# A change to a kernel

A Trainium2 kernel in raw Bass. Each change is traced through the code before it is run; then its result is given, and at the end why.

## The inputs

The reference program's inputs, by name, type and shape:

~~~text
x: float32 [8, 128, 256]
fside_S2_0: float32 [128]
ctx_2048: float32 [8, 128, 256]
mask_SxS2_bc0: bool [128, 128]
mask_BxS2_bk0: bool [8, 128]
L0_attn_Wq: float32 [256, 256]
L0_attn_Wk: float32 [256, 256]
L0_attn_Wv: float32 [256, 256]
L0_attn_Wo: float32 [256, 256]
L0_attn_bo: float32 [256]
L0_xattn_k: float32 [16, 256]
L0_ffn_shared_w1: float32 [2, 256, 176]
L0_ffn_shared_b1: float32 [2, 176]
L0_ffn_shared_w2: float32 [2, 176, 256]
L0_ffn_shared_b2: float32 [2, 256]
L0_ffn_routed_w1: float32 [16, 256, 176]
L0_ffn_routed_b1: float32 [16, 176]
L0_ffn_routed_w2: float32 [16, 176, 256]
L0_ffn_routed_b2: float32 [16, 256]
L0_ffn_centroids: float32 [16, 256]
L0_ffn_bias: float32 [16]
L1_attn_Wq: float32 [256, 256]
L1_attn_bq: float32 [256]
L1_attn_Wk: float32 [256, 256]
L1_attn_bk: float32 [256]
L1_attn_Wv: float32 [256, 256]
L1_attn_bv: float32 [256]
L1_attn_Wo: float32 [256, 256]
L1_attn_bo: float32 [256]
L1_xattn_Wq: float32 [256, 256]
L1_xattn_bq: float32 [256]
L1_xattn_Wk: float32 [64, 256]
L1_xattn_bk: float32 [64]
L1_xattn_Wv: float32 [64, 256]
L1_xattn_bv: float32 [64]
L1_xattn_Wo: float32 [256, 256]
L1_xattn_bo: float32 [256]
L1_ffn_router_w: float32 [32, 256]
L1_ffn_e_bias: float32 [32]
L1_ffn_W_gate: float32 [32, 256, 128]
L1_ffn_W_up: float32 [32, 256, 128]
L1_ffn_W_down: float32 [32, 128, 256]
L1_ffn_shared_gate: float32 [256, 256]
L1_ffn_shared_up: float32 [256, 256]
L1_ffn_shared_down: float32 [256, 256]
~~~

## The kernel

This version passes the check below. Parts that the changes do not touch are left out, as marked.

~~~python
from contextlib import ExitStack
import concourse.bass as bass
from concourse import mybir
from concourse.alu_op_type import AluOpType as ALU
ACT = mybir.ActivationFunctionType
AX = mybir.AxisListType
F32 = mybir.dt.float32
BF16 = mybir.dt.bfloat16
F16 = mybir.dt.float16
U8 = mybir.dt.uint8
U16 = mybir.dt.uint16
P = 128
B = 8
D = 256
DC = D // P
T = B * P
# ... lines 17 to 19 left out
HF = 512
NH = T // HF
CH, CI = 16, 8
NS, NR, FF, KR = 2, 16, 176, 4
NE0 = NS + NR
F0 = NE0 * FF
NB0 = -(-F0 // P)
# ... lines 27 to 33 stand in the diff
SC = SLOTS // P
SCALE1 = 2.5
ESPAN = [(0, 11), (11, 22), (22, 32)]
# ... lines 37 to 40 left out
def decoder_kernel(nc, A, out):
    ctx = ExitStack()
    with ctx:
        def sb(name, shape, dt=F32):
            return ctx.enter_context(nc.sbuf_tensor(name, shape, dt))
        sems = {}
        def S(name):
            if name not in sems:
                sems[name] = ctx.enter_context(nc.semaphore(name))
            return sems[name]
        X = sb("X", [P, B, D])
# ... lines 52 to 57 left out
        WTs = [sb(f"WT{i}", [P, 4, DC, D]) for i in range(2)]
# ... lines 59 to 63 left out
        before = sb("before", [P, P], BF16)
        onesb = sb("onesb", [P, P], BF16)
        slot_iota = sb("slot_iota", [P, CAP])
# ... lines 67 to 81 left out
        mx = sb("mx", [P, 4, 8], BF16)
# ... lines 83 to 106 left out
        attT = R2[:, 15488:15488 + 2 * D].rearrange("p (n c t) -> p n c t", n=2, c=DC)
# ... lines 108 to 143 left out
        Pm = R2[:, 0:B * SLOTS // 2].bitcast(F16).rearrange("p (b s) -> p b s", b=B)
# ... lines 145 to 148 left out
        w3 = R2[:, 15408:15408 + B * 48].bitcast(F16).rearrange("p (b e) -> p b e", b=B)
# ... lines 150 to 156 left out
        vl1 = wr0[:, 1344:1600].rearrange("p (b e) -> p b e", b=B)
# ... lines 158 to 182 left out
        t2 = pb1[:, 320:448].rearrange("p (g a) -> p g a", a=2)
        sel1 = pb1[:, 448:704].rearrange("p (b e) -> p b e", b=B)
        selb1 = pb1[:, 704:832].bitcast(BF16).rearrange("p (b e) -> p b e", b=B)
# ... lines 186 to 195 left out
        PS = ctx.enter_context(nc.psum_tensor("PS", [P, 8, 512], F32))
        def bank(i, n=512, parts=P):
            return PS[0:parts, i, 0:n]
        g_scr = nc.dram_tensor("g_scr", (NE0, T), F32, kind="Internal").ap()
        qk_scr = [nc.dram_tensor(f"qk_scr{i}", (4, D, T), F16, kind="Internal").ap() for i in range(3)]
        SELF0 = dict(n="a0", pair=pair0, LM=LMs, H=16, dv=16, upb=2, wt=0, sc=0.25, qb=0, vb=None, ob=0, KS=KSa)
        SELF1 = dict(n="a1", pair=pair1, LM=LMs, H=16, dv=16, upb=2, wt=1, sc=0.25, qb=1, vb=1, ob=2, KS=KSb)
        CROSS = dict(n="ax", LM=LMs, H=32, dv=8, upb=4, wt=0, sc=float(8.0 ** -0.5), qb=2, vb=3, ob=4, KS=KSx)
        ATTENTIONS = [SELF0, SELF1, CROSS]
        def past(c, event):
            total = 0
            for a in ATTENTIONS[:ATTENTIONS.index(c)]:
                units = a["upb"] * B
                total += {"qk_ps": 2 * 4, "qk_hi": 2 * 4, "qk": 2 * 4, "stacked": 16 * 12, "parked": 16 * 2,
                          "s": units, "st": units, "pv": units, "nT": units, "t1": units, "att": units,
                          "lm": 2 * units, "mx": 2 * units, "exp": 2 * units}.get(event, B)
            return total
        FIRST = [(SELF0, 0)]
        SECOND = [(SELF1, 0), (CROSS, CROSS_FROM)]
        def units_of(c):
            return c["upb"] * B
        def steps(run, more):
            c, start = run[-1]
            return range(start + units_of(c) + more)
        def unit_at(run, t, lag):
            for c, start in run:
                u = t - start - lag
                if 0 <= u < units_of(c):
                    return c, u
            return None, None
        def batch_at(run, t, lag):
            c, u = unit_at(run, t, lag)
# ... lines 228 to 239 stand in the diff
                return [(4 * (4 * gh + j) + 2 * rp + k, 32 * (2 * rp + k), 24, 4 * gh + j)
                        for k in range(2) for j in range(4)]
            return [(8 * (u % 2) + 2 * j + k, 64 * k, 48, 4 * (u % 2) + j) for k in range(2) for j in range(4)]
        def mask_of(c, b):
            return xmask[:, b, :] if c is CROSS else causal[:, :]
        def first_products(c, half):
            return (1, 0) if c["n"] == "a1" and half == 0 else (0, 1)
# ... lines 247 to 271 left out
        UNITS = ([(blk, half) for blk in range(NB0 - TAIL) for half in range(NH)]
                 + [(blk, half) for half in range(NH) for blk in range(NB0 - TAIL, NB0)])
        N0 = len(UNITS)
        HALF_DONE = [max(i for i in range(N0) if UNITS[i][1] == half) for half in range(NH)]
# ... lines 276 to 292 left out
        def _(sp):
            def load(dst, src, sem, **kw):
                sp.dma_start(dst, src, **kw).then_inc(S(sem), 16)
# ... lines 296 to 298 left out
            def stack_rows(scr, to, parts, c, ts, sem):
# ... lines 300 to 302 left out
                for tile in range(tiles):
                    for term, part in enumerate(parts):
# ... lines 305 to 309 left out
                        sp.dma_start(to[row:row + dv, :, ts], src).then_inc(S(sem), 16)
            def stack(c):
                scr = qk_scr[ATTENTIONS.index(c)]
                for half in range(NH):
                    ts = slice(half * HF, (half + 1) * HF)
                    for n, w in enumerate(first_products(c, half)):
                        sp.wait_ge(S("att_qk_hi"), past(c, "qk_hi") + 4 * half + 2 * (n + 1))
                        sp.wait_ge(S("att_qk"), past(c, "qk") + 4 * half + 2 * (n + 1))
# ... lines 318 to 324 stand in the diff
            load(Toe[:, :, :], A["toe"], "toe_loaded")
            load(CT[:, :, :], A["ctx"], "ctx_loaded")
            load(WTs[1][:, :, :, :], A["wt_a1"], "w_a1")
            sp.wait_ge(S("att_st"), 2 * B)
            load(W1[:, :, :], A["w1"], "w_e0")
            load(W2[:, :, :], A["w2"], "w_e0")
            load(b2cat[:, :], A["b2"], "b_e0")
            load(m8[:, :], A["masks"], "b_ax")
            for half in range(NH):
                ts = slice(half * HF, (half + 1) * HF)
                sp.wait_ge(S("g0T"), half + 1)
                sp.dma_start(g_scr[:, ts], g0T[:, ts]).then_inc(S("g_parked"), 16)
            sp.wait_ge(S("g_parked"), 16 * NH)
            def gates(n):
                i = GATED[n]
                ts = slice(UNITS[i][1] * HF, (UNITS[i][1] + 1) * HF)
                if n >= 4:
                    sp.wait_ge(S("hg"), n - 3)
                for e, lo, hi in gate_rows(i):
                    sp.dma_start(grow[lo:hi, n % 4, :],
                                 g_scr[e:e + 1, ts].broadcast_to([hi - lo, HF])).then_inc(S(f"grow{n % 4}"), 16)
            for n in range(4):
                gates(n)
            sp.wait_ge(S("kx_lo"), NH)
            for part in range(2):
                sp.dma_start(qk_scr[2][2 + part, 0:64, :], kx[:, part, :]).then_inc(S("kx_parked"), 16)
            sp.wait_ge(S("att_proj"), B)
            load(WTs[0][:, :, :, :], A["wt_ax"], "w_ax")
            for n in range(4, len(GATED)):
                gates(n)
            stack(SELF1)
            sp.wait_ge(S("w16_hi"), 2 * NB0)
            sp.wait_ge(S("w16_lo"), 2 * NB0)
            sp.wait_ge(S("kx_parked"), 32)
            for half in range(NH):
                stack_rows(qk_scr[2], KSx, (2, 3, 2), CROSS, slice(half * HF, (half + 1) * HF), f"kx_stacked{half}")
# ... lines 361 to 369 stand in the diff
                sp.wait_ge(S("qx_lo"), 2 * (q + 1))
                for part in range(2):
                    sp.dma_start(qk_scr[2][part, :, ts].rearrange("(c p) t -> p c t", p=P),
                                 qx[:, part, :, ts]).then_inc(S("qx_parked"), 16)
# ... lines 374 to 379 stand in the diff
            experts(10, 12)
            experts(12, 16)
            sp.wait_ge(S("gather_ps"), 1)
            experts(16, 20)
            for gr in range(NGR):
                if gr + 5 < NGR:
                    sp.wait_ge(S("y_ps"), gr + 1)
                    experts(GE * (gr + 5), GE * (gr + 6))
                sp.wait_ge(S("yp"), gr + 1)
                for p in PIECES:
                    if p[0] // GE == gr and p[0] % 4 != 3:
                        sp.dma_start(*dense(p)).then_inc(S(f"yd{gr}"), 16)
            for b in range(B):
                sp.wait_ge(S("x_updated"), 5 * B + b + 1)
                sp.dma_start(out[:, b, :], X[:, b, :]).then_inc(S("stored"), 16)
            sp.wait_ge(S("stored"), 16 * B)
        @block.gpsimd
        def _(pool):
            chain = [0]
            def link(ins):
                chain[0] += 1
                ins.then_inc(S("pool_chain"), 1)
                pool.wait_ge(S("pool_chain"), chain[0])
# ... lines 403 to 416 left out
            g.affine_select(out=ident[:, :], in_=ident[:, :], compare_op=ALU.not_equal, fill=1.0, base=0,
                            pattern=[[-1, P]], channel_multiplier=1).then_inc(S("const"), 1)
            def add_row(c, stage, b):
                pool.wait_ge(S("rows"), 16)
                pool.wait_ge(S("ln_done"), stage * B + b + 1)
                g.tensor_tensor(X[:, b, :], X[:, b, :], bbc[:, c["ob"], :], ALU.add).then_inc(S("x_biased"), 1)
            def low_part(stage, b):
                pool.wait_ge(S("xh_hi"), split_before(stage) + b + 1)
                g.tensor_tensor(high_low(stage, b, 1), xn[:, b, :], high_low(stage, b, 0),
                                ALU.subtract).then_inc(S("xh_lo"), 1)
            def weights_low(sem, n, lo, w, hi):
# ... lines 428 to 439 stand in the diff
                            pool.wait_ge(S("xmask"), 2)
                        else:
                            pool.wait_ge(S("const"), 4)
                        n = number(c, u)
                        if n >= 3:
                            pool.wait_ge(S("att_st"), n - 2)
                        for k in range(2):
                            pool.wait_ge(S("att_mx"), 2 * n + k + 1)
                            g.tensor_tensor(LMs[:, n % 3, 4 * k:4 * k + 4, :],
# ... lines 449 to 463 stand in the diff
            g.affine_select(out=identb[:, :], in_=identb[:, :], compare_op=ALU.not_equal, fill=1.0, base=0,
                            pattern=[[-1, P]], channel_multiplier=1).then_inc(S("const"), 1)
            pool.wait_ge(S("const"), 1)
            g.tensor_scalar(negidb[:, :], ident[:, :], -1.0, None, ALU.mult).then_inc(S("const"), 1)
            link(g.memset(causal[:, :], 0.0))
            g.affine_select(out=causal[:, :], in_=causal[:, :], compare_op=ALU.is_ge, fill=NEG, base=0,
                            pattern=[[-1, P]], channel_multiplier=1).then_inc(S("const"), 1)
            pool.wait_ge(S("const"), 1)
            g.tensor_copy(identh[:, :], ident[:, :]).then_inc(S("const"), 1)
            band(chgroup, chgroup[:, :].rearrange("p (a i) -> p a i", a=CH), 0, CI - 1,
                 [[-CI, CH], [0, CI]]).then_inc(S("const"), 1)
            link(g.memset(onesb[:, :], 1.0))
            g.affine_select(out=before[:, :], in_=onesb[:, :], compare_op=ALU.is_ge, fill=0.0, base=-1,
                            pattern=[[1, P]], channel_multiplier=-1).then_inc(S("const"), 1)
            g.iota(slot_iota[:, :], pattern=[[1, CAP]], base=-1000, channel_multiplier=0,
                   allow_small_or_imprecise_dtypes=True).then_inc(S("const"), 1)
# ... lines 480 to 484 left out
            for h in range(CH):
                if h >= 2:
                    pool.wait_ge(S("conv_done"), 2 * (h - 1))
                for m in range(DC):
                    v = xnT[:, m, :].rearrange("p (b c) -> p b c", b=B)[:, :, h * CI:(h + 1) * CI]
                    k = ctxT[:, m, :].rearrange("p (b c) -> p b c", b=B)[:, :, h * CI:(h + 1) * CI]
                    g.tensor_tensor(kv[:, h % 2, m, :].rearrange("p (b j i) -> p b j i", b=B, j=CI),
                                    v.unsqueeze(2).broadcast_to([P, B, CI, CI]),
                                    k.unsqueeze(3).broadcast_to([P, B, CI, CI]),
                                    ALU.mult).then_inc(S("kv_ready"), 1)
                if h % 2 == 0:
# ... lines 496 to 498 left out
                    g.tensor_tensor(ub[:, b, :], ub[:, b, :], CT[:, b, :], ALU.mult).then_inc(S("ub"), 1)
            for b in range(B):
                pool.wait_ge(S("wb_ready"), b + 1)
                g.tensor_tensor(X[:, b, :], X[:, b, :], wb[:, b, :], ALU.add).then_inc(S("x_skip"), 1)
# ... lines 503 to 546 left out
        def _(act):
            s = nc.scalar
            chain = [0]
            def link(ins):
                chain[0] += 1
                ins.then_inc(S("act_chain"), 1)
                act.wait_ge(S("act_chain"), chain[0])
            def xnt(stage, b):
                act.wait_ge(S("xnT_ps"), stage * B + b + 1)
                if stage >= 2:
                    s.activation(xnT16[:, :, :, b * P:(b + 1) * P],
                                 turned(stage, b).bitcast(F16).rearrange("p (n c t) -> p n c t", n=2, c=DC),
                                 ACT.Copy).then_inc(S("xnT_ready"), 1)
                    return
                s.activation(xnT[:, :, b * P:(b + 1) * P], turned(stage, b).rearrange("p (c t) -> p c t", c=DC),
                             ACT.Copy).then_inc(S("xnT_ready"), 1)
            def high_part(stage, b):
# ... lines 564 to 567 left out
                s.activation(high_low(stage, b, 0), xn[:, b, :], ACT.Copy).then_inc(S("xh_hi"), 1)
            def weights_high(sem, hi, w):
                s.activation(hi, w, ACT.Copy).then_inc(S(sem + "_hi"), 1)
            def prepare(c, stage):
                act.wait_ge(S("small"), 16)
                i = 0
                for half in range(NH):
                    for b in range(4 * half, 4 * half + 4):
                        xnt(stage, b)
                    for w in first_products(c, half):
                        for cc in range(DC):
                            i += 1
                            act.wait_ge(S("att_qk_ps"), past(c, "qk_ps") + i)
                            s.activation(c["pair"][:, 2 * w, cc, half * HF:(half + 1) * HF], bank(2 * w + cc), ACT.Identity,
                                         bias=bcol[:, c["qb"], 2 * w + cc:2 * w + cc + 1]).then_inc(S("att_qk_hi"), 1)
# ... lines 583 to 585 left out
            def cross_keys():
                for half in range(NH):
# ... lines 588 to 590 left out
            def cross_queries(q, cc):
                act.wait_ge(S("qx_ps"), DC * q + cc + 1)
                s.activation(qx[:, 0, cc, q * 256:(q + 1) * 256], query_place(q, cc), ACT.Identity,
                             bias=bcol[:, 2, cc:cc + 1]).then_inc(S("qx_hi"), 1)
            def attention(run):
                if run is SECOND:
# ... lines 597 to 603 stand in the diff
                        weights_high("w16ax", W16ax[:, 0], WTs[0][:, 0])
                    if run is SECOND and t - CROSS_FROM in (16, 20):
# ... lines 606 to 611 stand in the diff
                        act.wait_ge(S("att_pv"), n + 1)
                        if n >= 2:
                            act.wait_ge(S("att_t1"), n - 1)
                        w = P if c is CROSS else 2 * P
                        s.activation(nT[:, n % 2, 0:w], bank(5, w), ACT.Copy).then_inc(S("att_nT"), 1)
# ... lines 617 to 631 stand in the diff
                    if c:
                        n = number(c, u)
                        act.wait_ge(S("att_st"), n + 1)
                        if n >= 4:
                            act.wait_ge(S("att_pv"), n - 3)
                        for k in range(2):
# ... lines 638 to 644 stand in the diff
            act.dma_start(small[:, :], A["small"]).then_inc(S("small"), 16)
            act.dma_start(bbc[:, :, :], A["rows"]).then_inc(S("rows"), 16)
            prepare(SELF0, 0)
            attention(FIRST)
            for b in range(B):
                act.wait_ge(S("ln_done"), B + b + 1)
                s.activation(ub[:, b, :], xn[:, b, :], ACT.Copy, scale=skip[:, 0:1]).then_inc(S("xn_skip"), 1)
            def up_high(blk):
# ... lines 653 to 655 left out
                s.activation(w1s[blk % RINGW][:, 0, :, 0:m], W1[:, :, blk * P:blk * P + m],
                             ACT.Copy).then_inc(S("w16_hi"), 1)
            def down_high(blk):
                m = block_rows(blk)
                s.activation(w2s[blk % RINGW][0:m, 0, :], W2[0:m, blk, :], ACT.Copy).then_inc(S("w16_hi"), 1)
# ... lines 661 to 771 left out
        def _(dve):
            v = nc.vector
            chain = [0]
            def link(ins):
                chain[0] += 1
                ins.then_inc(S("dve_chain"), 1)
                dve.wait_ge(S("dve_chain"), chain[0])
# ... lines 779 to 783 left out
                v.tensor_tensor(x, x, src, ALU.add).then_inc(S("x_updated"), 1)
# ... lines 785 to 803 left out
            def prepare(c, half_done=None):
# ... lines 805 to 810 left out
                for half in range(NH):
# ... lines 812 to 826 left out
                    for b in range(4 * half, 4 * half + 4):
                        dve.wait_ge(S("att_v_ps"), past(c, "v_ps") + b + 1)
# ... lines 829 to 832 left out
                        else:
                            v.tensor_tensor(to, of, bbc[:, c["vb"], :].rearrange("p (h e) -> p h e", h=16),
                                            ALU.add).then_inc(S("att_v"), 1)
            def cross_keys():
                for half in range(NH):
                    ts = slice(half * HF, (half + 1) * HF)
                    dve.wait_ge(S("kx_hi"), half + 1)
                    v.scalar_tensor_tensor(kx[:, 1, ts], bank(6 + half, parts=64), bcol[0:64, 2, 2:3], kx[:, 0, ts],
                                           ALU.add, ALU.subtract).then_inc(S("kx_lo"), 1)
                dve.wait_ge(S("vx_ps"), 1)
                v.tensor_tensor(VX[:, :, :], bank(3).rearrange("p (b e) -> p b e", b=B),
                                bbc[:, 3, 0:64].unsqueeze(1).broadcast_to([P, B, 64]), ALU.add).then_inc(S("vx"), 1)
            def cross_values(part):
# ... lines 846 to 852 left out
                elif part == 2:
                    dve.wait_ge(S("b_ax"), 16)
                    v.tensor_tensor(xmask[:, :, :], mk8[:, :, :],
                                    mq8[:, :].unsqueeze(1).broadcast_to([P, B, P]), ALU.max).then_inc(S("xmask"), 1)
                else:
                    dve.wait_ge(S("xmask"), 1)
                    v.tensor_scalar(xmask[:, :, :], xmask[:, :, :], NEG, None, ALU.mult).then_inc(S("xmask"), 1)
            def cross_queries(q, cc):
                ts = slice(q * 256, (q + 1) * 256)
                dve.wait_ge(S("qx_hi"), DC * q + cc + 1)
# ... lines 863 to 870 stand in the diff
                        nb = past(c, "t2") + u // upb
                        dve.wait_ge(S("att_t1"), n + 1)
                        r = rec[:, n % 2, :].rearrange("p (j k) -> p j k", j=4)
                        if c is CROSS:
# ... lines 875 to 879 left out
                            to = att[:, nb % 2, u % 2 * P:(u % 2 + 1) * P].rearrange("p (j k d) -> p j k d", j=4, k=2)
                        if u % upb == 0 and nb >= 2:
                            dve.wait_ge(S("att_t2"), nb - 1)
# ... lines 883 to 912 stand in the diff
                        cross_values(t // 2)
            prepare(SELF0)
            attention(FIRST)
            dve.wait_ge(S("ctx_loaded"), 16)
            dve.wait_ge(S("ln_done"), 2 * B)
            def skipped(b):
                dve.wait_ge(S("skip_ps"), b + 1)
                v.tensor_tensor(wb[:, b, :], CT[:, b, :], bank(4 + b % 2, 256), ALU.mult).then_inc(S("wb_ready"), 1)
            for h in range(CH):
                for m in range(DC):
# ... lines 923 to 926 left out
                    v.tensor_tensor(z, bank(i % 4).rearrange("p (b j i) -> p b j i", b=B, j=CI),
                                    x1.unsqueeze(2).broadcast_to([P, B, CI, CI]), ALU.mult).then_inc(S("z"), 1)
                    dve.wait_ge(S("z"), i + 1)
                    v.tensor_reduce(oT[:, m, :].rearrange("p (b c) -> p b c", b=B)[:, :, h * CI:(h + 1) * CI],
                                    z, AX.X, ALU.add).then_inc(S("oT"), 1)
# ... lines 932 to 956 left out
            v.tensor_tensor(gf0[:, :, NS:NE0], gv0, gr0.unsqueeze(2).broadcast_to([P, B, NR]),
                            ALU.mult).then_inc(S("gf0"), 1)
            def gated(i):
                if i in GATED:
# ... lines 961 to 965 left out
                    v.tensor_tensor(hg[0:m, i % 3, :], hid[0:m, i % 4, :], grow[0:m, n % 4, :],
                                    ALU.mult).then_inc(S("hg"), 1)
# ... lines 968 to 975 left out
            def half_done(half):
                dve.wait_ge(S("down0"), HALF_DONE[half] + 1)
                for t in range(4):
                    flat_update(half, t)
            def flat_update(half, t):
                b = 4 * half + t
                dve.wait_ge(S("x_flat"), b + 1)
                update(b, 2, summed(half, t))
            for i in range(N0):
                gated(i)
                if i >= 1:
# ... lines 987 to 997 stand in the diff
            attention(SECOND)
            v.memset(gs1[:, :, NG1:13], NEG)
            link(v.memset(mk1[:, :, E1:36], NEG))
            dve.wait_ge(S("score1"), 1)
            link(v.tensor_tensor(sb1, rs1, ebias[:, :].unsqueeze(1).broadcast_to([P, B, E1]), ALU.add))
            pairs = sb1.rearrange("p b e -> p (b e)").rearrange("p (g a c) -> p g a c", a=2, c=2)
            v.tensor_reduce(big1, pairs, AX.X, ALU.max)
            link(v.tensor_reduce(small1, pairs, AX.X, ALU.min))
            v.tensor_tensor(t1, big1[:, :, 0], big1[:, :, 1], ALU.add)
            link(v.tensor_tensor(t2, big1, small1, ALU.add))
            link(v.tensor_tensor(t2[:, :, 0], t2[:, :, 0], t2[:, :, 1], ALU.max))
# ... lines 1009 to 1018 left out
            link(v.tensor_tensor(mk1[:, :, 0:E1].rearrange("p b (g k) -> p b g k", g=NG1),
                                 sb1.rearrange("p b (g k) -> p b g k", g=NG1),
                                 gmask1.unsqueeze(3).broadcast_to([P, B, NG1, E1 // NG1]), ALU.mult))
            for b in range(B):
                ins = v.max(m81[:, b, :], mk1[:, b, 0:E1])
            link(ins)
            link(v.memset(m81[:, :, K1:8], NEG))
            for b in range(B):
                ins = v.match_replace(out=rp1[:, b, :], in_to_replace=m81[:, b, :], in_values=mk1[:, b, :], imm_value=FAR)
# ... lines 1028 to 1049 stand in the diff
                    link(v.tensor_tensor(gt1, gt1, w3[:, :, part * E1:(part + 1) * E1], ALU.subtract))
            v.memset(su1, 0.0).then_inc(S("w3"), 1)
            link(v.memset(Xp[:, :, SLOTS:SLOTS + 24], 0.0))
            dve.wait_ge(S("gather_ps"), 1)
            for k, (e0, e1) in enumerate(ESPAN):
                v.tensor_copy(Xp[:, 1, e0 * CAP:e1 * CAP], bank(2 * k + 1, (e1 - e0) * CAP)).then_inc(S("Xp1"), 1)
            dve.wait_ge(S("slot_of"), 1)
            for hb in range(2):
# ... lines 1058 to 1063 left out
                v.tensor_reduce(wslot[:, 5 * hb:5 * hb + 5], wprod, AX.XY, ALU.add).then_inc(S("wslot"), 1)
# ... lines 1065 to 1070 left out
            for gr in range(NGR):
# ... lines 1072 to 1074 left out
                v.tensor_tensor(eh[:, gr % 2], esig[:, gr % 2],
                                bank(gr % 2).rearrange("p (a w) -> p a w", a=2)[:, :, I1:2 * I1], ALU.mult).then_inc(S("eh"), 1)
# ... lines 1077 to 1079 left out
            for k in range(SC):
                dve.wait_ge(S("y_hi"), k + 1)
                v.scalar_tensor_tensor(Y2[:, 1, k, :], Yd[:, k, :], wslot[:, k:k + 1],
                                       Y2[:, 0, k, :], ALU.mult, ALU.subtract).then_inc(S("y_lo"), 1)
# ... lines 1084 to 1087 left out
        def _(pe):
            PRODUCTS = ((0, 0), (0, 1), (1, 0))
            def mm(o_, l, r, start, stop):
                return nc.tensor.matmul(o_, l, r, start=start, stop=stop)
# ... lines 1092 to 1098 left out
            def xnt(stage, b):
# ... lines 1100 to 1103 left out
                if stage >= 2:
                    pe.wait_ge(S("xh_hi"), split_before(stage) + b + 1)
                    pe.wait_ge(S("xh_lo"), split_before(stage) + b + 1)
                    o_ = turned(stage, b).bitcast(F16).rearrange("p (n c t) -> p n c t", n=2, c=DC)
# ... lines 1108 to 1121 left out
            def prepare(c, stage):
                WT = WTs[c["wt"]]
                def queries_or_keys(half, w):
                        pe.wait_ge(S("xnT_ready"), stage * B + 4 * half + 4)
                        for cc in range(DC):
                            if half:
                                pe.wait_ge(S("att_qk"), past(c, "qk") + 4)
# ... lines 1129 to 1137 left out
                def values(half):
                    for b in range(4 * half, 4 * half + 4):
                        ring = value_ring(c, half)
                        if b >= ring:
                            pe.wait_ge(S("att_v"), past(c, "v") + b - ring + 1)
# ... lines 1143 to 1153 left out
            def cross_keys():
                pe.wait_ge(S("x_updated"), 2 * B)
                for half in range(NH):
                    for dc in range(DC):
                        ins = mm(bank(6 + half, parts=64), wkv[:, 0, dc, :], ctxT[:, dc, half * HF:(half + 1) * HF], dc == 0, dc == 1)
                    ins.then_inc(S("kx_ps"), 1)
            def cross_values():
                for b in range(B):
                    for dc in range(DC):
                        ins = mm(PS[:, 3, b * 64:(b + 1) * 64], ctxT[:, dc, b * P:(b + 1) * P], wkv[:, 1, dc, :], dc == 0, dc == 1)
                ins.then_inc(S("vx_ps"), 1)
# ... lines 1165 to 1172 stand in the diff
            def attention(run):
                def mask(c, u):
                    upb = c["upb"]
                    b, first = divmod(u, upb)
                    if c is CROSS and first == 0 and b % 2 == 0:
                        pe.wait_ge(S(f"qx_stacked{b // 2}"), 16 * 12)
                    if b % 4 == 0 and first == 0:
                        if c is CROSS:
                            pe.wait_ge(S(f"kx_stacked{b // 4}"), 16 * 12)
                        else:
                            pe.wait_ge(S(f"att_stacked{b // 4}"), past(c, "stacked") + 16 * 12)
# ... lines 1184 to 1189 left out
                    for k in range(2):
                        if n >= 1:
                            pe.wait_ge(S("att_mx"), 2 * n + k - 1)
                        mm(bank(k), identb[:, :], m_.unsqueeze(1).broadcast_to([P, 4, P]), True, False)
                def scores(c, u):
# ... lines 1195 to 1200 left out
                    ins.then_inc(S("att_s"), 1)
                def less_max(c, u):
                    n = number(c, u)
                    for k in range(2):
                        i = 2 * n + k
                        pe.wait_ge(S("att_lm"), i + 1)
# ... lines 1207 to 1220 left out
                def pv(c, u):
                    n = number(c, u)
                    b = u // c["upb"]
                    pe.wait_ge(S("att_exp"), 2 * n + 2)
                    for k in range(2):
                        for j in range(4):
                            h = unit_heads(c, u)[4 * k + j][0]
                            if c is CROSS:
                                w = 256 * b + 16 + 32 * kv_head(c, h) - 16 * k
                                ins = mm(PS[32 * j:32 * j + 32, 5, 0:P], VCz[:, w:w + 32],
                                         PTm[:, n % 4, 4 * k + j, :], k == 0, k == 1)
                            else:
                                ins = mm(PS[32 * j:32 * j + 32, 5, k * P:(k + 1) * P], VS[:, b, h, :],
                                         PTm[:, n % 4, 4 * k + j, :], True, True)
                    ins.then_inc(S("att_pv"), 1)
                c0, _ = run[0]
                pe.wait_ge(S("att_v"), past(c0, "v") + B)
                pe.wait_ge(S("att_qk"), past(c0, "qk") + 8)
                pe.wait_ge(S("const"), 5)
                products = turned_x = updates = transposed = asked = 0
                for t in steps(run, 12):
                    c, u = unit_at(run, t, 0)
# ... lines 1243 to 1248 stand in the diff
                        scores_by_key(c, u)
                    if products:
                        pe.wait_ge(S("att_nT"), products)
                    if turned_x:
                        pe.wait_ge(S("xnT_ready"), turned_x)
# ... lines 1254 to 1260 stand in the diff
                    if run is SECOND:
# ... lines 1262 to 1271 stand in the diff
                        pe.wait_ge(S("att_nT"), n + 1)
                        if n >= 1:
                            pe.wait_ge(S("att_att"), n)
# ... lines 1275 to 1281 stand in the diff
                        if updates:
                            pe.wait_ge(S("x_updated"), updates)
                        for cc in range(DC):
# ... lines 1285 to 1300 stand in the diff
            keep_busy(32)
            turn, queries_or_keys, values = prepare(SELF0, 0)
            for half in range(NH):
                turn(half)
                pe.wait_ge(S("w_a0"), 16)
                for w in first_products(SELF0, half):
                    queries_or_keys(half, w)
                values(half)
            attention(FIRST)
            pe.wait_ge(S("ctxT_loaded"), 16)
            pe.wait_ge(S("small"), 16)
            pe.wait_ge(S("const"), 6)
            pe.wait_ge(S("toe_loaded"), 16)
            for h in range(CH):
# ... lines 1315 to 1323 left out
                if h % 2 == 1:
# ... lines 1325 to 1328 left out
                    mm(bank(4 + b % 2, 256), chgroup[:, :], ub[:, b, :], True, True).then_inc(S("skip_ps"), 1)
            pe.wait_ge(S("oT"), DC * CH)
            pe.wait_ge(S("xnT_ready"), 2 * B)
            for b in range(B):
                if b >= 2:
                    pe.wait_ge(S("x_updated"), B + b - 1)
# ... lines 1335 to 1381 left out
            pe.wait_ge(S("g0T"), NH)
            pe.wait_ge(S("b_e0"), 16)
            turn, queries_or_keys, values = prepare(SELF1, 3)
            for i in range(N0):
                if i + 3 < N0:
                    up(i + 3)
                if i == 1:
                    pe.wait_ge(S("kx_lo"), NH)
# ... lines 1390 to 1397 left out
            pe.wait_ge(S("x_updated"), 3 * B)
            values(0)
            pe.wait_ge(S("att_qk"), past(SELF1, "qk") + 2)
            turn(1)
            for w in first_products(SELF1, 1):
                queries_or_keys(1, w)
            values(1)
            attention(SECOND)
            pe.wait_ge(S("xnT_ready"), 6 * B)
            pe.wait_ge(S("w16r_lo"), 2)
            for b in range(B):
# ... lines 1409 to 1414 stand in the diff
                half, ic = divmod(j, DC)
                ts = slice(half * HF, (half + 1) * HF)
# ... lines 1417 to 1434 stand in the diff
                for part in range(2):
                    for k, (e0, e1) in enumerate(ESPAN):
                        for dc in range(DC):
                            ins = mm(bank(2 * k + dc, (e1 - e0) * CAP), xs[part][:, b, dc * P:(dc + 1) * P],
                                     Pm[:, b, e0 * CAP:e1 * CAP], b == 0 and part == 0, b == B - 1 and part == 1)
            ins.then_inc(S("gather_ps"), 1)
            pe.wait_ge(S("w3"), 1)
            for k in range(SC):
                for b in range(B):
                    ins = mm(PS[:, 6 + k // 5, k % 5 * 96:(k % 5 + 1) * 96], Pm[:, b, k * P:(k + 1) * P], w3[:, b, :],
# ... lines 1445 to 1447 left out
            def turn_onehots(k):
# ... lines 1449 to 1452 left out
                o_ = PS[:, 6 + k % 2, :].bitcast(F16)
# ... lines 1454 to 1504 left out
            for b in range(B):
                o_ = bank(b, D)
# ... lines 1507 to 1512 left out
def lay_out(a):
    import numpy as np
    def wt(*ws):
# ... lines 1516 to 1553 left out
    return dict(
# ... lines 1555 to 1563 left out
        b2=np.concatenate([a["L0_ffn_shared_b2"], a["L0_ffn_routed_b2"]]),
        experts=np.concatenate([gate, up, a["L1_ffn_W_down"].transpose(1, 0, 2)], axis=2))
# ... lines 1566 to 1580 left out
~~~

## The check

Each version is built for the chip and then run in the instruction-level simulator with its race detector on. The run must end, and the outputs must be finite and agree with the reference within bounds. A version can fail by a data race, a semaphore race, a deadlock, NaN or inf, wrong values, a read of memory that it has not written, or a refusal by the build. The simulator fills memory that was never written with NaN and refuses most reads of bytes that still belong to an earlier tile.

## Change 1, to the kernel above

~~~diff
--- before.py
+++ after.py
@@ -27,7 +27,7 @@
 LAST0 = F0 - (NB0 - 1) * P
 E1, I1, NG1, TKG, K1 = 32, 128, 8, 3, 4
 TAIL = 7
-CROSS_FROM = 20
+CROSS_FROM = 18
 RINGW = 8
 CAP = -(-5 * T // (4 * E1))
 SLOTS = E1 * CAP
@@ -228,12 +228,18 @@
             if c and u % c["upb"] == c["upb"] - 1:
                 return c, u // c["upb"]
             return None, None
+        def turned_at(run, t):
+            c, b = batch_at(run, t, 9)
+            if run is FIRST or c is CROSS or (c and b < 2):
+                return c, b
+            c, b = batch_at(run, t, 10)
+            return (c, b) if c is SELF1 and b >= 2 else (None, None)
         def number(c, u):
             return past(c, "s") + u
         STAGE = {"a0": 0, "a1": 3, "ax": 4}
-        QUERIES = {15: [(0, 0)], 16: [(0, 1)], 19: [(1, 0)], 21: [(1, 1)], 23: [(2, 0)], 25: [(2, 1)], 27: [(3, 0)], 29: [(3, 1)]}
+        QUERIES = {13: [(0, 0)], 14: [(0, 1)], 18: [(1, 0)], 20: [(1, 1)], 22: [(2, 0)], 24: [(2, 1)], 26: [(3, 0)], 28: [(3, 1)]}
         def query_place(q, cc):
-            return bank(1, 256) if (q, cc) == (0, 1) else PS[:, 5, 256:512]
+            return PS[:, 5, 256:512]
         def unit_heads(c, u):
             if c is CROSS:
                 gh, rp = divmod(u % 4, 2)
@@ -318,7 +324,6 @@
                         for part in (2 * w, 2 * w + 1):
                             sp.dma_start(scr[part, :, ts].rearrange("(c p) t -> p c t", p=P),
                                          c["pair"][:, part, :, ts]).then_inc(S(f"att_parked{half}{w}"), 16)
-                    for w in first_products(c, half):
                         sp.wait_ge(S(f"att_parked{half}{w}"), past(c, "parked") + 32)
                         stack_rows(scr, (QS, c["KS"])[w], ((0, 0, 1), (2, 3, 2))[w], c, ts, f"att_stacked{half}")
             stack(SELF0)
@@ -361,9 +366,6 @@
             def experts(e0, e1):
                 gr = e0 // GE
                 sp.dma_start(weights_of(e0, e1), A["experts"][:, e0:e1, :]).then_inc(S(f"ew{gr}"), 16)
-            experts(0, 4)
-            experts(4, 8)
-            experts(8, 10)
             for q in range(4):
                 ts = slice(q * 256, (q + 1) * 256)
                 sp.wait_ge(S("qx_hi"), 2 * (q + 1))
@@ -374,6 +376,9 @@
                 sp.wait_ge(S("qx_parked"), 32 * (q + 1))
                 sp.wait_ge(S("att_st"), past(SELF1, "st") + 2 * SELF1["upb"] * (q + 1))
                 stack_rows(qk_scr[2], QS, (0, 0, 1), CROSS, ts, f"qx_stacked{q}")
+            experts(0, 4)
+            experts(4, 8)
+            experts(8, 10)
             sp.wait_ge(S("att_proj"), 2 * B)
             load(WTs[1][:, :, :, :], A["wt_s1"], "w_s1")
             sp.wait_ge(S("att_st"), past(CROSS, "st") + 4 * B)
@@ -428,12 +433,15 @@
                 pool.wait_ge(S(sem + "_hi"), n)
                 g.tensor_tensor(lo, w, hi, ALU.subtract).then_inc(S(sem + "_lo"), 1)
             def attention(run):
-                for t in steps(run, 11):
+                for t in steps(run, 9):
                     if run is SECOND and t == 8:
                         weights_low("w16ax", 1, W16ax[:, 1], WTs[0][:, 0], W16ax[:, 0])
                     if run is SECOND and t - CROSS_FROM in (18, 22):
                         w = (t - CROSS_FROM) // 4 - 4
                         weights_low("w16s1", w + 1, W16s1[:, w, 1], WTs[1][:, w], W16s1[:, w, 0])
+                    c, b = batch_at(run, t, 8)
+                    if c and c is not SELF0:
+                        low_part(STAGE[c["n"]] + 1, b)
                     c, u = unit_at(run, t, 0)
                     if c:
                         if c is CROSS:
@@ -449,15 +457,12 @@
                                             mx[:, n % 4, 4 * k:4 * k + 4].unsqueeze(2).broadcast_to([P, 4, P]),
                                             mask_of(c, u // c["upb"]).unsqueeze(1).broadcast_to([P, 4, P]),
                                             ALU.subtract).then_inc(S("att_lm"), 1)
-                    c, b = batch_at(run, t, 8)
+                    c, b = batch_at(run, t, 6)
                     if c:
                         rstd_of(STAGE[c["n"]] + 1, b)
-                    c, b = batch_at(run, t, 10)
+                    c, b = batch_at(run, t, 8)
                     if c is SELF1:
                         add_row(CROSS, 4, b)
-                    c, b = batch_at(run, t, 10)
-                    if c and c is not SELF0:
-                        low_part(STAGE[c["n"]] + 1, b)
             for b in range(0, B, 4):
                 rstd_of(0, b, 4)
             link(g.memset(identb[:, :], 0.0))
@@ -597,7 +602,7 @@
                     for half in range(NH):
                         for w in range(2):
                             act.wait_ge(S(f"att_parked{half}{w}"), past(SELF1, "parked") + 32)
-                for t in steps(run, 13):
+                for t in steps(run, 12):
                     if run is SECOND and t == 6:
                         act.wait_ge(S("w_ax"), 16)
                         act.wait_ge(S("vc"), 3)
@@ -606,6 +611,14 @@
                         w = (t - CROSS_FROM) // 4 - 4
                         act.wait_ge(S("w_s1"), 16)
                         weights_high("w16s1", W16s1[:, w, 0], WTs[1][:, w])
+                    c, b = batch_at(run, t, 6)
+                    if c:
+                        n = past(c, "t2") + b
+                        act.wait_ge(S("att_t2"), n + 1)
+                        if n >= 2:
+                            act.wait_ge(S("att_proj"), n - 1)
+                        s.activation(attT[:, n % 2, :, :], bank(6, 256).rearrange("p (c t) -> p c t", c=DC),
+                                     ACT.Copy).then_inc(S("att_attT"), 1)
                     c, u = unit_at(run, t, 5)
                     if c:
                         n = number(c, u)
@@ -617,15 +630,7 @@
                     if run is SECOND:
                         for q, cc in QUERIES.get(t - 1, []):
                             cross_queries(q, cc)
-                    c, b = batch_at(run, t, 7)
-                    if c:
-                        n = past(c, "t2") + b
-                        act.wait_ge(S("att_t2"), n + 1)
-                        if n >= 2:
-                            act.wait_ge(S("att_proj"), n - 1)
-                        s.activation(attT[:, n % 2, :, :], bank(6, 256).rearrange("p (c t) -> p c t", c=DC),
-                                     ACT.Copy).then_inc(S("att_attT"), 1)
-                    c, b = batch_at(run, t, 11 if run is FIRST else 12)
+                    c, b = turned_at(run, t - 1)
                     if c:
                         xnt(STAGE[c["n"]] + 1, b)
                     c, u = unit_at(run, t, 2)
@@ -638,7 +643,7 @@
                             s.activation(PTm[:, n % 4, 4 * k:4 * k + 4, :],
                                          bank(2 + (2 * n + k) % 3).rearrange("p (h q) -> p h q", h=4),
                                          ACT.Exp, scale=c["sc"]).then_inc(S("att_exp"), 1)
-                    c, b = batch_at(run, t, 10)
+                    c, b = batch_at(run, t, 7)
                     if c and c is not SELF0:
                         high_part(STAGE[c["n"]] + 1, b)
             act.dma_start(WTs[0][:, :, :, :], A["wt_a0"]).then_inc(S("w_a0"), 16)
@@ -863,8 +868,19 @@
                 v.scalar_tensor_tensor(qx[:, 1, cc, ts], query_place(q, cc), bcol[:, 2, cc:cc + 1], qx[:, 0, cc, ts],
                                        ALU.add, ALU.subtract).then_inc(S("qx_lo"), 1)
             def attention(run):
-                for t in steps(run, 10):
-                    c, u = unit_at(run, t, 6)
+                for t in steps(run, 8):
+                    c, u = unit_at(run, t, 0)
+                    if c:
+                        n = number(c, u)
+                        if c is not CROSS:
+                            dve.wait_ge(S("const"), 4)
+                        dve.wait_ge(S("att_s"), n + 1)
+                        if n >= 4:
+                            dve.wait_ge(S("att_lm"), 2 * (n - 3))
+                        for k in range(2):
+                            v.tensor_reduce(mx[:, n % 4, 4 * k:4 * k + 4], bank(k).rearrange("p (h k) -> p h k", h=4),
+                                            AX.X, ALU.max).then_inc(S("att_mx"), 1)
+                    c, u = unit_at(run, t, 5)
                     if c:
                         n = number(c, u)
                         upb, dv = c["upb"], c["dv"]
@@ -883,30 +899,18 @@
                         link(v.reciprocal(r, o[:, :, :, dv]))
                         v.tensor_tensor(to, o[:, :, :, 0:dv], r.unsqueeze(3).broadcast_to([P, 4, 2, dv]),
                                         ALU.mult).then_inc(S("att_att"), 1)
-                    done, b = batch_at(run, t, 8)
+                    if run is SECOND:
+                        for q, cc in QUERIES.get(t - 1, []):
+                            cross_queries(q, cc)
+                    done, b = batch_at(run, t, 6)
                     if done:
                         stage = STAGE[done["n"]]
                         dve.wait_ge(S("att_proj"), past(done, "proj") + b + 1)
                         dve.wait_ge(S("x_biased"), [0, 0, 0, 1, 2][stage] * B + b + 1)
                         add_to_x(b, PS[:, 6, 256:512])
-                    if run is SECOND:
-                        for q, cc in QUERIES.get(t - 1, []):
-                            cross_queries(q, cc)
-                    c, u = unit_at(run, t, 0)
-                    if c:
-                        n = number(c, u)
-                        if c is not CROSS:
-                            dve.wait_ge(S("const"), 4)
-                        dve.wait_ge(S("att_s"), n + 1)
-                        if n >= 4:
-                            dve.wait_ge(S("att_lm"), 2 * (n - 3))
-                        for k in range(2):
-                            v.tensor_reduce(mx[:, n % 4, 4 * k:4 * k + 4], bank(k).rearrange("p (h k) -> p h k", h=4),
-                                            AX.X, ALU.max).then_inc(S("att_mx"), 1)
-                    if done:
                         dve.wait_ge(S("x_updated"), stage * B + b + 1)
                         variance(b)
-                    c, b = batch_at(run, t, 9)
+                    c, b = batch_at(run, t, 7)
                     if c:
                         normalise(STAGE[c["n"]] + 1, b)
                     if run is SECOND and t in (1, 3, 5, 7):
@@ -987,11 +991,13 @@
                     hidden_low(i - 1)
                 if i == 2:
                     cross_keys()
-                if HALF_DONE[0] + 2 <= i < HALF_DONE[0] + 6:
+                late = i - HALF_DONE[0]
+                if late in (2, 3):
                     dve.wait_ge(S("down0"), HALF_DONE[0] + 1)
-                    flat_update(0, i - HALF_DONE[0] - 2)
-                if i == HALF_DONE[0] + 6:
-                    for b in range(4):
+                    for t in range(2 * late - 4, 2 * late - 2):
+                        flat_update(0, t)
+                if late in (5, 6):
+                    for b in range(2 * late - 10, 2 * late - 8):
                         normalise(3, b)
             hidden_low(N0 - 1)
             prepare(SELF1, half_done)
@@ -1028,22 +1034,22 @@
             link(ins)
             link(v.tensor_tensor(sel1, rp1[:, :, 0:E1], mk1[:, :, 0:E1], ALU.not_equal))
             v.tensor_copy(selb1, sel1).then_inc(S("selb1"), 1)
+            dve.wait_ge(S("rank_ps"), 1)
+            link(v.scalar_tensor_tensor(vl1.rearrange("p b e -> p (b e)"), sel1.rearrange("p b e -> p (b e)"), -1000.0,
+                                        bank(3, B * E1), ALU.mult, ALU.add))
+            dve.wait_ge(S("att_proj"), 3 * B)
+            for b in range(B):
+                v.tensor_tensor(Pm[:, b, :].rearrange("p (e c) -> p e c", e=E1),
+                                vl1[:, b, :].unsqueeze(2).broadcast_to([P, E1, CAP]),
+                                slot_iota[:, :].unsqueeze(1).broadcast_to([P, E1, CAP]),
+                                ALU.is_equal).then_inc(S("Pm"), 1)
+            dve.wait_ge(S("Pm"), B)
             link(v.tensor_tensor(gt1, sel1, rs1, ALU.mult))
             link(v.tensor_reduce(su1, gt1, AX.X, ALU.add))
             link(v.tensor_scalar(su1, su1, 1e-20, None, ALU.add))
             link(v.reciprocal(rc1, su1))
             link(v.tensor_tensor(gt1, gt1, rc1.unsqueeze(2).broadcast_to([P, B, E1]), ALU.mult))
             link(v.tensor_scalar(gt1, gt1, SCALE1, None, ALU.mult))
-            dve.wait_ge(S("rank_ps"), 1)
-            link(v.scalar_tensor_tensor(vl1.rearrange("p b e -> p (b e)"), sel1.rearrange("p b e -> p (b e)"), -1000.0,
-                                        bank(3, B * E1), ALU.mult, ALU.add))
-            dve.wait_ge(S("att_proj"), 3 * B)
-            for b in range(B):
-                v.tensor_tensor(Pm[:, b, :].rearrange("p (e c) -> p e c", e=E1),
-                                vl1[:, b, :].unsqueeze(2).broadcast_to([P, E1, CAP]),
-                                slot_iota[:, :].unsqueeze(1).broadcast_to([P, E1, CAP]),
-                                ALU.is_equal).then_inc(S("Pm"), 1)
-            dve.wait_ge(S("Pm"), B)
             for part in range(3):
                 link(v.tensor_copy(w3[:, :, part * E1:(part + 1) * E1], gt1))
                 if part < 2:
@@ -1165,8 +1171,6 @@
             def cross_queries(q, cc):
                 pe.wait_ge(S("w16ax_lo"), 1)
                 pe.wait_ge(S("xnT_ready"), 4 * B + 2 * (q + 1))
-                if (q, cc) == (0, 1):
-                    pe.wait_ge(S("att_mx"), 2 * past(CROSS, "s"))
                 ins = three(query_place(q, cc), lambda n, dc: W16ax[:, n, dc, cc * P:(cc + 1) * P],
                             lambda n, dc: xnT16[:, n, dc, q * 256:(q + 1) * 256])
                 ins.then_inc(S("qx_ps"), 1)
@@ -1243,6 +1247,16 @@
                     if c:
                         mask(c, u)
                         scores(c, u)
+                    c, b = batch_at(run, t, 6)
+                    if c:
+                        pe.wait_ge(S("att_attT"), transposed)
+                        if updates:
+                            pe.wait_ge(S("x_updated"), updates)
+                        n = past(c, "t2") + b
+                        for cc in range(DC):
+                            ins = mm(PS[:, 6, 256:512], attT[:, n % 2, cc, :], WTs[c["wt"]][:, 3, cc, :], cc == 0, cc == 1)
+                        ins.then_inc(S("att_proj"), 1)
+                        updates = STAGE[c["n"]] * B + b + 1
                     c, u = unit_at(run, t, 2)
                     if c:
                         less_max(c, u)
@@ -1254,7 +1268,7 @@
                     if asked:
                         pe.wait_ge(S("qx_hi"), asked)
                         pe.wait_ge(S("qx_lo"), asked)
-                    c, b = batch_at(run, t, 10 if run is FIRST else 11)
+                    c, b = turned_at(run, t)
                     if c:
                         xnt(STAGE[c["n"]] + 1, b)
                         turned_x = (STAGE[c["n"]] + 1) * B + b + 1
@@ -1262,10 +1276,6 @@
                         for q, cc in QUERIES.get(t, []):
                             cross_queries(q, cc)
                             asked = DC * q + cc + 1
-                    c, u = unit_at(run, t, 4)
-                    if c:
-                        pv(c, u)
-                        products = number(c, u) + 1
                     c, u = unit_at(run, t, 5)
                     if c:
                         n = number(c, u)
@@ -1275,7 +1285,11 @@
                         for k in range(1 if c is CROSS else 2):
                             ins = tr(PS[:, 7, k * P:(k + 1) * P], nT[:, n % 2, k * P:(k + 1) * P])
                         ins.then_inc(S("att_t1"), 1)
-                    c, b = batch_at(run, t, 6)
+                    c, u = unit_at(run, t, 4)
+                    if c:
+                        pv(c, u)
+                        products = number(c, u) + 1
+                    c, b = batch_at(run, t, 5)
                     if c:
                         n = past(c, "t2") + b
                         pe.wait_ge(S("att_att"), past(c, "att") + c["upb"] * (b + 1))
@@ -1285,16 +1299,6 @@
                             ins = tr(PS[:, 6, cc * P:(cc + 1) * P], att[:, n % 2, cc * P:(cc + 1) * P])
                         ins.then_inc(S("att_t2"), 1)
                         transposed = n + 1
-                    c, b = batch_at(run, t, 7)
-                    if c:
-                        pe.wait_ge(S("att_attT"), transposed)
-                        if updates:
-                            pe.wait_ge(S("x_updated"), updates)
-                        n = past(c, "t2") + b
-                        for cc in range(DC):
-                            ins = mm(PS[:, 6, 256:512], attT[:, n % 2, cc, :], WTs[c["wt"]][:, 3, cc, :], cc == 0, cc == 1)
-                        ins.then_inc(S("att_proj"), 1)
-                        updates = STAGE[c["n"]] * B + b + 1
                     if not any(unit_at(run, t, lag)[0] for lag in range(4)):
                         keep_busy(3, 4)
             pe.wait_ge(S("const"), 1)
@@ -1409,6 +1413,15 @@
                 ins = three(PS[:, 2, b * E1:(b + 1) * E1], lambda n, dc: xnT16[:, n, dc, b * P:(b + 1) * P],
                             lambda n, dc: rw16[:, n, dc, :])
             ins.then_inc(S("score1_ps"), 1)
+            def ranks():
+                pe.wait_ge(S("selb1"), 1)
+                pe.wait_ge(S("const"), 8)
+                for b in range(B):
+                    o_ = PS[:, 3, b * E1:(b + 1) * E1]
+                    for b2 in range(b):
+                        mm(o_, onesb[:, :], selb1[:, b2, :], b2 == 0, False)
+                    ins = mm(o_, before[:, :], selb1[:, b, :], b == 0, True)
+                ins.then_inc(S("rank_ps"), 1)
             WT = WTs[1]
             pe.wait_ge(S("w_s1"), 16)
             for j in range(NH * DC):
@@ -1417,18 +1430,12 @@
                 if j >= 2:
                     pe.wait_ge(S("s_up"), j - 1)
                 for w in range(2):
+                    if (j, w) == (NH * DC - 1, 1):
+                        ranks()
                     pe.wait_ge(S("w16s1_lo"), w + 1)
                     ins = three(bank(4 + 2 * (j % 2) + w), lambda n, dc: W16s1[:, w, n, dc, ic * P:(ic + 1) * P],
                                 lambda n, dc: xnT16[:, n, dc, ts])
                 ins.then_inc(S("s_ps"), 1)
-            pe.wait_ge(S("selb1"), 1)
-            pe.wait_ge(S("const"), 8)
-            for b in range(B):
-                o_ = PS[:, 3, b * E1:(b + 1) * E1]
-                for b2 in range(b):
-                    mm(o_, onesb[:, :], selb1[:, b2, :], b2 == 0, False)
-                ins = mm(o_, before[:, :], selb1[:, b, :], b == 0, True)
-            ins.then_inc(S("rank_ps"), 1)
             pe.wait_ge(S("s_up"), NH * DC)
             for b in range(B):
                 pe.wait_ge(S("Pm"), b + 1)
~~~

### Trace

1. The diff, hunk by hunk.
   - `CROSS_FROM` goes from 20 to 18.
   - `turned_at` is new. The `QUERIES` keys become 13, 14, 18, 20, 22, 24, 26, 28. `query_place` is always bank 5, columns 256:512.
   - SP `stack`: the wait on `att_parked` joins the parking loop. `experts(0..10)` move behind the query loop.
   - Pool: 9 extra steps instead of 11; `low_part` lag 10 to 8 and ahead of the mask work; `rstd_of` lag 8 to 6; `add_row` lag 10 to 8.
   - ACT: 12 extra steps; `attT` lag 7 to 6, ahead of `nT`; `xnt` follows `turned_at(run, t - 1)`; `high_part` lag 10 to 7.
   - DVE: row maxima move first; division by the row sum goes from lag 6 to 5; `cross_queries` moves before the X update; update lag 8 to 6; `normalise` lag 9 to 7.
   - DVE dense loop: `flat_update` and `normalise(3, b)` run in pairs.
   - DVE router: `vl1` and `Pm` are computed before the gates `gt1`, `su1`, `rc1`.
   - PE: the `att_mx` wait for query (0, 1) is removed; projection lag 7 to 6, moved up; `tr` at lag 5 now precedes `pv`; t2 lag 6 to 5; `ranks()` is called inside the shared product loop.

2. Timetable of SECOND. SELF1 has `upb` 2, so 16 units at t = 0 to 15. CROSS has `upb` 4, so 32 units at t = 18 to 49. With lag 5, t = 5 gives SELF1 u = 0, t = 14 gives u = 9, t = 20 gives u = 15, t = 21 and 22 give nothing, and t = 23 gives CROSS u = 0. The last, t = 54, gives CROSS u = 31. `steps(run, 8)` on DVE reaches t = 57, and the lag 7 `normalise` of the last batch is at t = 49 + 7 = 56. Pool's lag 8 is 57 with range end 18 + 32 + 9 = 59. Both ranges cover their last work.

3. Projection and bank 6. Does the projection at lag 6 overlap a read of bank 6? For SELF units a batch closes at odd u. At t = 6, t2 of batch 0 (lag 5) writes columns 0:256. At t = 7, ACT waits `att_t2`, copies `attT` and increments `att_attT`; PE waits `att_attT >= transposed`, then writes 256:512. DVE at t = 7 waits `att_proj` and reads. At t = 8 PE's next t2 first runs `if updates: pe.wait_ge(S("x_updated"), updates)`. That wait closes the overlap.

4. FIRST through one step, as a deadlock question. At t = 7, DVE does maxima for u = 7 (PE's `scores` comes first in its step), then division for u = 2, waiting `att_t1 >= 3`. PE issues that transpose in its own step 7, after waits on `att_nT` for products of step 6. ACT's `nT` copy of u = 2 in step 7 waits only on `att_pv >= 3`, from PE step 6, and `att_t1 >= 1`. Next in PE's step is a t2 wait on `att_att`, which DVE's lag 5 block of the same step supplies. `asked` is 0 throughout FIRST. No cycle appears here, but the fact matters: DVE step t now needs PE's lag 5 transpose of the same step t. Formerly, lag 6 on DVE needed PE step t - 1.

5. Queries in bank 5. Can ACT and DVE read it while PE writes? Query (0, 0) is issued at PE step 13, followed by `tr` of u = 8 and `pv` of u = 9 into bank 5. ACT step 14 waits `att_pv` for u = 9, copies `nT`, then makes `qx_hi`. DVE reads after `qx_hi`. PE's next write to bank 5 follows the waits on `att_nT`, `qx_hi` and `qx_lo`. So the bank is kept single-user, by these waits on `asked`. They must themselves be satisfiable.

6. Is `qx_lo >= 1` satisfiable at PE step 14? After step 13, `asked = DC * 0 + 0 + 1 = 1`. In step 14 PE runs, in order: mask and scores of u = 14, no projection (u = 8 does not close a batch), `less_max` and `scores_by_key` of u = 12, the `att_nT` wait, any `xnT_ready` wait, and then
   `pe.wait_ge(S("qx_hi"), asked)` and `pe.wait_ge(S("qx_lo"), asked)`.
   Only below that come `xnt`, `cross_queries(0, 1)` and `c, u = unit_at(run, t, 5)` with the transpose that does `ins.then_inc(S("att_t1"), 1)`.
   `qx_hi` 1 comes from ACT step 14 as in step 5.
   `qx_lo` 1 comes only from DVE's `cross_queries(0, 0)`, under `QUERIES.get(t - 1)`, so from DVE step 14.

7. DVE step 14 in order: the maxima of u = 14, whose `att_s` PE has supplied; then `c, u = unit_at(run, t, 5)`, which gives SELF1, u = 9. `number` is past(SELF1, "s") + 9 = 16 + 9 = 25, so `dve.wait_ge(S("att_t1"), n + 1)` asks for 26. The `cross_queries` call stands after this block.
   Count of `att_t1`: FIRST gives 16, SECOND steps 5 to 13 give u = 0 to 8, which is 9, total 25. The 26th increment is the transpose of u = 9, in PE step 14, behind PE's wait on `qx_lo >= 1`.
   So PE waits for `qx_lo` 1, which DVE would produce after `att_t1` 26, which PE would produce after that same wait. Could another line increment either semaphore? `qx_lo` has one increment, in DVE's `cross_queries`; `att_t1` has one, in PE's transpose. Each engine meets its waits in its stream order, so neither passes.

8. Does the old timing explain why this was safe? Old query (0, 0) was at t = 15; DVE step 16 with lag 6 took u = 10, transposed in PE step 15, before the `asked` wait of step 16. The lag cut from 6 to 5, with queries still behind the division, is what closes the loop.

9. Remaining places. SP reaches the query loop without needing PE beyond its state at this point: it waits on `qx_hi` 2, later than the stall. `Pm` before the gates changes order, not operands: `sel1` is written under `link` and `vl1` is linked. `ranks()` waits on `selb1`, which needs only `score1` work. The paired `flat_update` covers t = 0 to 3, and `normalise(3, b)` covers b = 0 to 3. The place of `turned` is in left-out lines, so its bank cannot be checked; all of the router work lies after the stall.

10. Weighing. The cycle of steps 6 and 7 depends on no timing: it is reached in SECOND at t = 14 on every schedule, and the first attention has no query waits that could trigger it sooner. No printed line shows a certain race before it; the unseen `turned` bank is the remaining uncertainty. The forecast is that PE and DVE stop on `qx_lo` and `att_t1`, and the run never ends.

Verdict before the run: it deadlocks (chance of passing: 4 in 100).

### Result

The version deadlocked.

~~~text
DeadlockException: Deadlock detected!
simulate(): machine quiescent with 10 timeline(s) still parked — deadlock:
  Core 0: DVE waits for PE, PE waits for DVE.
  Core 0: DVE is stuck at I-3743 (Reciprocal, kernel.py:899): att_t1 (Sem208) is 25 and must be >= 26. PE I-7604 (Matmult, kernel.py:1100) would add 1, but comes 9 instructions after I-7594, where PE is stuck; 38 more instructions would add to it.
  Core 0: PE is stuck at I-7594 (EventSemaphore, just before kernel.py:1097): qx_lo (Sem140) is 0 and must be >= 1. DVE I-3747 (TensorScalarPtr, kernel.py:868) would add 1, but comes 2 instructions after I-3743, where DVE is stuck; 7 more instructions would add to it.
  Core 0: SP is stuck at I-311 (EventSemaphore, just before kernel.py:374): qx_hi (Sem139) is 1 and must be >= 2. ACT I-2148 (Activation, kernel.py:598) would add 1, but comes 6 instructions after I-2139, where ACT is stuck; 6 more instructions would add to it.
  Core 0: PL is stuck at I-1053 (TensorTensor, kernel.py:430): xh_hi (Sem184) is 19 and must be >= 20. ACT I-2140 (Activation, kernel.py:573) would add 1, but comes 1 instruction after I-2139, where ACT is stuck; 12 more instructions would add to it.
  Core 0: ACT is stuck at I-2139 
~~~

## Trying a fix

Steps 6 and 7 already found this. PE's `qx_lo` wait (0, needs 1) precedes its `att_t1` transpose; DVE's division waits for `att_t1` (25, needs 26) before producing `qx_lo`. Moving DVE's `cross_queries` between maxima and division breaks the cycle and keeps lag 5.

~~~diff
--- before.py
+++ after.py
@@ -881,4 +881,7 @@
                             v.tensor_reduce(mx[:, n % 4, 4 * k:4 * k + 4], bank(k).rearrange("p (h k) -> p h k", h=4),
                                             AX.X, ALU.max).then_inc(S("att_mx"), 1)
+                    if run is SECOND:
+                        for q, cc in QUERIES.get(t - 1, []):
+                            cross_queries(q, cc)
                     c, u = unit_at(run, t, 5)
                     if c:
@@ -900,7 +903,4 @@
                         v.tensor_tensor(to, o[:, :, :, 0:dv], r.unsqueeze(3).broadcast_to([P, 4, 2, dv]),
                                         ALU.mult).then_inc(S("att_att"), 1)
-                    if run is SECOND:
-                        for q, cc in QUERIES.get(t - 1, []):
-                            cross_queries(q, cc)
                     done, b = batch_at(run, t, 6)
                     if done:
~~~

At step 14 DVE now needs only `att_s` from PE's scores and `qx_hi` from ACT, which rests on PE step 13. Then `qx_lo` releases PE for the transpose. Later query steps have the same order, and the X update still follows the queries. The main risk is a fault hidden by the stall: the unseen bank of `turned`, or buffers that likely share storage in the reordered router. Chance of passing: 74 in 100.

The patched version failed with a data race.

~~~text
RaceCondition: Single-core race (core 0)
WRITE(VP) without proper synchronization with prior op READ(VP) which is DVE instruction #740, but this WRITE is only synchronized with DVE instructions through #739. The current op is SDMA packets on HWDGE queue of SP (qSPDynamicHW) engines 0,1,2,3,4,5,6,7,8,9,10,11,12,13,14,15 (#245 on engine 0).
Prior Instruction I-4244 : DVE TensorTensor wait:S[Pm]>=8 out=[dt.float32@wr0_set+1088:[[2064, 128], [1, 256]]] in=[dt.float32@VP_set+1472:[[4096, 128], [1, 256]], dt.float32@wr0_set:[[2064, 128], [1, 256]]] op=AluOpType.mult  update:S[dve_chain]++1
Current Instruction I-391 :  SP DMACopy wait:S[gather_ps]>=1 out=[dt.float32@VP_set:[[4096, 128], [1, 3072]]] in=[dt.float32@in_experts_dram_set+12288:[[24576, 128], [1, 3072]]] queue=qSPDynamicHW mode=Copy oob_is_err=True cce_op=AluOpType.bypass single_packet=False ant_dge_precooked=True  update:S[ew4]+=16
~~~

### A second try, on top of the first

The first fault is gone; another that it hid now shows. SP's DMA I-391, `experts(16, 20)`, writes `VP` columns 0 to 3071 after `gather_ps` 1. DVE's I-4244, #740, is `gt1 = sel1 * rs1`; it reads `sel1` at `VP` 1472. `gather_ps` follows `Pm` 8, and the change put the gates behind `Pm`, so it vouches only for DVE through #739. With the buffers where they are, a repair must put this read before the DMA. Moving the product back ahead of `rank_ps` orders both its inputs before `Pm`, including `rs1`, whose place in `wr0` likely has later users. The other gates stay late. As `rc1` is left out and may likewise lie in `VP`, SP also waits for `w3` 1, which `memset(su1)` raises after the last gate operation.

~~~diff
--- before.py
+++ after.py
@@ -386,4 +386,5 @@
             experts(12, 16)
             sp.wait_ge(S("gather_ps"), 1)
+            sp.wait_ge(S("w3"), 1)
             experts(16, 20)
             for gr in range(NGR):
@@ -1035,4 +1036,5 @@
             link(v.tensor_tensor(sel1, rp1[:, :, 0:E1], mk1[:, :, 0:E1], ALU.not_equal))
             v.tensor_copy(selb1, sel1).then_inc(S("selb1"), 1)
+            link(v.tensor_tensor(gt1, sel1, rs1, ALU.mult))
             dve.wait_ge(S("rank_ps"), 1)
             link(v.scalar_tensor_tensor(vl1.rearrange("p b e -> p (b e)"), sel1.rearrange("p b e -> p (b e)"), -1000.0,
@@ -1045,5 +1047,4 @@
                                 ALU.is_equal).then_inc(S("Pm"), 1)
             dve.wait_ge(S("Pm"), B)
-            link(v.tensor_tensor(gt1, sel1, rs1, ALU.mult))
             link(v.tensor_reduce(su1, gt1, AX.X, ALU.add))
             link(v.tensor_scalar(su1, su1, 1e-20, None, ALU.add))
~~~

DVE's read of `sel1` now precedes `Pm`, and with it `gather_ps`; `w3` covers the remaining gate operations before SP writes `VP`. DVE raises `w3` before it waits for `gather_ps`, so the added wait closes no cycle. `gt1` keeps its old position relative to `vl1`. What remains is a hidden overlap of `rc1` or `su1` with a buffer that another engine fills after `gather_ps`, or a fault in the unseen expert part. Chance of passing: 83 in 100.

The patched version passed the check.

The run confirms that the deadlock and the reported race are gone (the patched version was not run on a chip). By the code, the patch cures both with more order than needed: the `w3` wait alone puts the read of `sel1` before SP's write. Moving the product as well gives up part of the later gates, for a guess about later users of `rs1` in left-out lines. With the product moved, the `w3` wait in turn rests on a guess about `rc1`. Two sentences of the tries were too strong. At step 14 DVE needs more than `att_s` and `qx_hi`: its maxima also wait for `att_lm` from Pool, for the unit four before, which closes no cycle. Only the product `gt1 = sel1 * rs1` is back ahead of `vl1`; the later operations on `gt1` stay behind `Pm`.

## Why change 1 failed

The deciding rule comes from the code: each engine meets its waits in stream order. The passing kernel divided at lag 6, needing the transpose that PE had made one step earlier, so queries behind the division did no harm. A chip would hang too (not run); the Trainium skill's page on debugging hangs lists an unsatisfiable set of semaphore waits as a cause.

The second fault has its own rule, also from the code: a semaphore vouches for another engine's reads only as far as the increments behind it follow those reads. In the passing kernel the gates stood before `Pm`, and PE's gather waits for `Pm`, so SP's wait on `gather_ps` also covered the last read of `sel1`. With the gates behind `Pm`, that cover was lost, although each value computed was still the same. SP's `w3` wait supplies it, since DVE raises `w3` behind every gate operation.

The trace in hindsight. Steps 6 and 7 decided the deadlock. Step 4 is false at its example t = 7: "Next in PE's step is a t2 wait on `att_att`". Lag 5 gives unit 2, which closes no batch; the t2 comes at t = 8, for unit 3. Its conclusion is unaffected.

Step 9 stopped too early at "`Pm` before the gates changes order, not operands". That is true of the values, but `gather_ps`, which SP awaits before `experts(16, 20)`, no longer implied that the gates were finished. The first try's run showed the race. Step 10's "the unseen `turned` bank is the remaining uncertainty" therefore left one out. The patched version passed with the place of `turned` unchanged.

To carry over. When a software pipeline's lag is shortened so that one engine needs another's work from the same step, list both engines' waits and increments in stream order for the first step where an extra task, here the queries, adds its own waits. When operations move behind an increment, check also which other engines used that increment, directly or through a later one, as leave to overwrite their operands or to read their results.
